# A change to a kernel

A Trainium2 kernel in Tile for eight cores. Each change is traced through the code before it is run; then its result is given, and at the end why.

## The inputs

From the reference program:

~~~python
kernel_name = 'mk_prb_d1_jaxref_r8_4b669b'
~~~

The reference program's inputs, by name, type and shape, before any split over the cores:

~~~text
L0_attn_x: bfloat16 [16, 512, 128]
L0_attn_W_qkv: bfloat16 [128, 3072]
L0_attn_b_qkv: bfloat16 [3072]
L0_attn_W_out: bfloat16 [1024, 128]
L0_attn_b_out: bfloat16 [128]
L0_ffn_wqkv: bfloat16 [2, 128, 1536]
L0_ffn_q_scale: bfloat16 [2, 64]
L0_ffn_k_scale: bfloat16 [2, 64]
L0_ffn_wo: bfloat16 [2, 512, 128]
L0_ffn_ln_g: bfloat16 [2, 128]
L0_ffn_ln_b: bfloat16 [2, 128]
L0_ffn_w1: bfloat16 [2, 128, 682]
L0_ffn_b1: bfloat16 [2, 682]
L0_ffn_w2: bfloat16 [2, 341, 128]
L0_ffn_b2: bfloat16 [2, 128]
~~~

## The kernel

This version passes the check below.

~~~python
import numpy as np
import ml_dtypes
import concourse.bass as bass
from concourse import mybir
BF = mybir.dt.bfloat16
F32 = mybir.dt.float32
ACT = mybir.ActivationFunctionType
ALU = mybir.AluOpType
def input_shard_spec():
    return {"L0_attn_x": (("core_a", "core_b", "hbm"), None, None)}
def _tables():
    D, n, win = 64, 512, 64
    half = np.arange(0, D, 2, dtype=np.float64)
    inv = 1.0 / 10000.0 ** (half / D)
    t = np.arange(n, dtype=np.float64)
    fr = t[:, None] * inv[None, :]
    fr = np.concatenate([fr, fr], -1)
    base = (half + 0.4 * D) / (1.4 * D)
    sc = base[None, :] ** ((t - n // 2) / float(win // 2))[:, None]
    sc = np.concatenate([sc, sc], -1)
    sign = np.where(np.arange(D) < D // 2, -1.0, 1.0)[None, :]
    cos, sin = np.cos(fr), np.sin(fr) * sign
    tabs = [cos * sc, sin * sc, cos / sc, sin / sc]
    out = np.stack([np.concatenate([a.T, a.T], 0) for a in tabs], 1)
    return np.ascontiguousarray(out.astype(np.float32)).astype(ml_dtypes.bfloat16)
def _consts():
    ident = np.eye(128)
    cent = np.eye(128) - 1.0 / 128
    mean = np.full((128, 128), 1.0 / 128)
    sel = np.zeros((128, 8, 128))
    for hp in range(8):
        sel[:64, hp, 2 * hp] = 1
        sel[64:, hp, 2 * hp + 1] = 1
    out = np.concatenate([ident, cent, mean, sel.reshape(128, 1024)], 1)
    return np.ascontiguousarray(out.astype(np.float32)).astype(ml_dtypes.bfloat16)
def kernel(tc, ins, outs):
    nc = tc.nc
    V, A, G, P, S = nc.vector, nc.scalar, nc.gpsimd, nc.tensor, nc.sync
    x_d = ins["L0_attn_x"]
    out_d = outs[0]
    tab_d = nc.inline_tensor(_tables(), name="rot_tables")
    con_d = nc.inline_tensor(_consts(), name="consts")
    from contextlib import ExitStack
    with ExitStack() as es:
        es.enter_context(nc.allow_non_contiguous_dma("layouts"))
        es.enter_context(nc.allow_low_precision("bf16"))
        cp = es.enter_context(tc.tile_pool(name="const", bufs=1))
        wk = es.enter_context(tc.tile_pool(name="work", bufs=2))
        ps = es.enter_context(tc.tile_pool(name="psum", bufs=1, space=bass.MemoryType.PSUM))
        dp = es.enter_context(tc.tile_pool(name="dram", bufs=1, space=bass.MemoryType.DRAM))
        def ct(shape, name, dt=BF):
            return cp.tile(shape, dt, name=name)
        x_sb = ct([128, 8, 128], "x_sb")
        S.dma_start(out=x_sb[:], in_=x_d[:, :, :].rearrange("b (k p) c -> p (b k) c", p=128))
        con = ct([128, 11 * 128], "con")
        S.dma_start(out=con[:], in_=con_d[:, :])
        ident, cent, meanm = con[:, 0:128], con[:, 128:256], con[:, 256:384]
        sel = con[:, 384:].rearrange("p (h m) -> p h m", h=8)
        wf = []
        for l in range(2):
            w = ct([128, 1536], f"wqkv{l}")
            wf.append(w)
        S.dma_start(out=wf[0][:], in_=ins["L0_ffn_wqkv"][0, :, :])
        tab = wk.tile([128, 4, 512], BF, name="tab", tag="act", bufs=2)
        S.dma_start(out=tab[:], in_=tab_d[:, :, :])
        sc = ct([128, 2, 4], "sc")
        for i, nm in enumerate(("L0_ffn_q_scale", "L0_ffn_k_scale")):
            src = ins[nm]
            for hf in range(2):
                for q in range(2):
                    b0 = hf * 64 + q * 32
                    S.dma_start(out=sc[b0:b0 + 32, :, 2 * i:2 * i + 1],
                                in_=src[:, q * 32:q * 32 + 32].rearrange("l (d o) -> d l o", o=1))
                    S.dma_start(out=sc[b0:b0 + 32, :, 2 * i + 1:2 * i + 2],
                                in_=src[:, (1 - q) * 32:(1 - q) * 32 + 32].rearrange("l (d o) -> d l o", o=1))
        wqkv = ct([128, 3072], "wqkv_m")
        S.dma_start(out=wqkv[:, 0:2048], in_=ins["L0_attn_W_qkv"][:, 0:2048])
        S.dma_start(out=wqkv[:, 2048:], in_=ins["L0_attn_W_qkv"][:, 2048:])
        bq = ct([128, 8], "bq")
        S.dma_start(out=bq[:], in_=ins["L0_attn_b_qkv"][0:1024].rearrange("(h p) -> p h", p=128))
        bv = ct([128, 8], "bv")
        S.dma_start(out=bv[:], in_=ins["L0_attn_b_qkv"][2048:3072].rearrange("(h p) -> p h", p=128))
        bo = ct([128, 1], "bo")
        S.dma_start(out=bo[:], in_=ins["L0_attn_b_out"][:].rearrange("(p o) -> p o", o=1))
        wo = [ct([128, 4, 128], f"wo{l}") for l in range(2)]
        S.dma_start(out=wo[0][:], in_=ins["L0_ffn_wo"][0, :, :].rearrange("(h p) c -> p h c", p=128))
        w1 = [ct([128, 682], f"w1_{l}") for l in range(2)]
        S.dma_start(out=w1[0][:], in_=ins["L0_ffn_w1"][0, :, :])
        lng = ct([128, 2], "lng")
        lnb = ct([128, 2], "lnb")
        b2 = ct([128, 2], "b2")
        S.dma_start(out=lng[:], in_=ins["L0_ffn_ln_g"][:, :].rearrange("l p -> p l"))
        S.dma_start(out=lnb[:], in_=ins["L0_ffn_ln_b"][:, :].rearrange("l p -> p l"))
        S.dma_start(out=b2[:], in_=ins["L0_ffn_b2"][:, :].rearrange("l p -> p l"))
        FB = [(0, 114), (114, 114), (228, 113)]
        b1 = [ct([114, 6], f"b1_{l}") for l in range(2)]
        w2 = [ct([114, 3, 128], f"w2_{l}") for l in range(2)]
        def load_ffn(l):
            for j, (o, n) in enumerate(FB):
                for g in range(2):
                    S.dma_start(out=b1[l][0:n, 2 * j + g:2 * j + g + 1],
                                in_=ins["L0_ffn_b1"][l, g * 341 + o:g * 341 + o + n].rearrange("(p o) -> p o", o=1))
                S.dma_start(out=w2[l][0:n, j, :], in_=ins["L0_ffn_w2"][l, o:o + n, :])
        load_ffn(0)
        S.dma_start(out=wf[1][:], in_=ins["L0_ffn_wqkv"][1, :, :])
        wout = ct([128, 8, 128], "wout")
        S.dma_start(out=wout[:], in_=ins["L0_attn_W_out"][:, :].rearrange("(h p) c -> p h c", p=128))
        S.dma_start(out=wo[1][:], in_=ins["L0_ffn_wo"][1, :, :].rearrange("(h p) c -> p h c", p=128))
        S.dma_start(out=w1[1][:], in_=ins["L0_ffn_w1"][1, :, :])
        load_ffn(1)
        eps = ct([128, 1], "eps", F32)
        V.memset(eps[:], 1e-5)
        wrot = []
        for l in range(2):
            wr = ct([128, 1024], f"wrot{l}")
            sv = wf[l][:, 0:1024].rearrange("p (h t d) -> p h t d", t=2, d=32)
            dv = wr[:, :].rearrange("p (h t d) -> p h t d", t=2, d=32)
            G.tensor_copy(out=dv[:, :, 0, :], in_=sv[:, :, 1, :])
            G.tensor_copy(out=dv[:, :, 1, :], in_=sv[:, :, 0, :])
            wrot.append(wr)
        scf = ct([128, 2, 4], "scf", F32)
        V.tensor_copy(out=scf[:], in_=sc[:])
        ltab = []
        for l in range(2):
            t = ct([128, 4, 512], f"ltab{l}")
            for i in range(4):
                V.tensor_scalar(out=t[:, i, :], in0=tab[:, i, :], scalar1=scf[:, l, i:i + 1], scalar2=None, op0=ALU.mult)
            ltab.append(t)
        fvec = ct([128, 8], "fvec", F32)
        V.tensor_copy(out=fvec[:, 0:2], in_=lng[:])
        V.tensor_copy(out=fvec[:, 2:4], in_=lnb[:])
        V.tensor_copy(out=fvec[:, 4:6], in_=b2[:])
        bqf = ct([128, 8], "bqf", F32)
        V.tensor_copy(out=bqf[:], in_=bq[:])
        b1f = []
        for l in range(2):
            t = ct([114, 6], f"b1f{l}", F32)
            V.memset(t[:], 0.0)
            for j, (o, n) in enumerate(FB):
                V.tensor_copy(out=t[0:n, 2 * j:2 * j + 2], in_=b1[l][0:n, 2 * j:2 * j + 2])
            b1f.append(t)
        xnT = ct([128, 2, 512], "xnT")
        xT = [xnT, ct([128, 2, 512], "xT1", F32)]
        hT = ct([128, 2, 512], "hT")
        st = ct([128, 8, 6], "st", F32)
        mv = ct([128, 8, 2], "mv", F32)
        rs = ct([128, 8], "rs", F32)
        xn = wk.tile([128, 8, 128], BF, name="xn", tag="otm", bufs=1)
        for k in range(8):
            V.bn_stats(out=st[:, k, :], in_=x_sb[:, k, :])
            V.bn_aggr(out=mv[:, k, :], in_=st[:, k, :])
        A.preload_act_table_set("natural_log_exp_and_others")
        A.activation(out=rs[:], in_=mv[:, :, 1], func=ACT.Ln, bias=eps[:])
        A.activation(out=rs[:], in_=rs[:], func=ACT.Exp, scale=-0.5)
        for k in range(8):
            V.tensor_scalar(out=xn[:, k, :], in0=x_sb[:, k, :], scalar1=mv[:, k, 0:1], scalar2=rs[:, k:k + 1],
                            op0=ALU.subtract, op1=ALU.mult)
        G.memset(hT[64:128, :, 0:1], 0.0)
        for b in range(2):
            tp = ps.tile([128, 512], BF, name="tp", tag="f0", bufs=2)
            for k in range(4):
                P.transpose(tp[:, k * 128:(k + 1) * 128], xn[:, 4 * b + k, :], ident)
            V.tensor_copy(out=xnT[:, b, :], in_=tp[:])
            V.tensor_copy(out=hT[0:64, b, :], in_=tp[0:64, :])
            V.tensor_copy(out=hT[64:128, b, 1:512], in_=tp[64:128, 0:511])
        va_l = [ct([128, 4, 8, 65], f"va_l{b}") for b in range(2)]
        va_m = [wk.tile([128, 4, 16, 65], BF, name="va_m", bufs=1)] * 2
        for t in va_l + va_m[:1]:
            G.memset(t[:, :, :, 64:65], 1.0)
        va_s = [ct([128, 4, 520], f"va_s{b}") for b in range(2)]
        for t in va_s:
            G.memset(t[0:64, 0, :], 0.0)
        qk = [[ct([128, 576], f"qk{b}_{j}") for j in range(8)] for b in range(2)]
        for b in range(2):
            for j in range(4, 8):
                G.memset(qk[b][j][:, 0:64], 0.0)
        rdr = [[dp.tile([16, 512], BF, name=f"rdr{l}{b}") for b in range(2)] for l in range(2)]
        cnt = [0]
        cur = [0]
        def f_tile(shape, name, dt=F32):
            return ps.tile(shape, dt, name=name, tag=f"f{cur[0]}", bufs=2)
        def m_tile(shape, name, dt=F32):
            return ps.tile(shape, dt, name=name, tag="m", bufs=2)
        def s_tile(name):
            return ps.tile([128, 512], F32, name=name, tag="s", bufs=2)
        nosync = mybir.DependencyInfo(mybir.DependencyClass.NoSync, mybir.DependencyReason.DATA)
        fence = {"since": [], "last": None}
        def actx(*a, **k):
            ins = A.activation(*a, **k).ins
            if fence["last"] is not None:
                tc.add_manual_dep(ins, fence["last"], nosync, reason="act table order")
            fence["since"].append(ins.name)
            return ins
        def gelu_begin():
            fence["block"] = []
        def gelu(**k):
            ins = A.activation(func=ACT.Gelu, **k).ins
            for nm in (fence["since"] if not fence["block"] else fence["block"][-1:]):
                tc.add_manual_dep(ins, nm, nosync, reason="act table order")
            fence["block"].append(ins.name)
        def gelu_end():
            pre = A.preload_act_table_set("natural_log_exp_and_others").ins
            tc.add_manual_dep(pre, fence["block"][-1], nosync, reason="act table order")
            fence["last"] = pre.name
            fence["since"] = []
        hT1 = ct([128, 2, 512], "hT1")
        G.memset(hT1[64:128, :, 0:1], 0.0)
        fin = []
        mine = ct([128, 8, 128], "mine")
        FBN = FB
        def qk_stage(l, b, hin):
            for k in range(4):
                vp = f_tile([128, 512], "vp")
                P.matmul(vp[:], hin[:, b, k * 128:(k + 1) * 128], wf[l][:, 1024:1536], start=True, stop=True)
                actx(out=va_l[b][:, k, :, 0:64], in_=vp[:].rearrange("p (h d) -> p h d", d=64), func=ACT.Copy)
                if k % 2:
                    yield 1.0
            vflat = va_l[b][:].rearrange("p k h d -> p k (h d)")
            S.dma_start(out=va_s[b][0:64, 1:4, :], in_=vflat[64:128, 0:3, :])
            S.dma_start(out=va_s[b][64:128, :, :], in_=vflat[0:64, :, :])
            sqs = []
            trs = []
            for j in range(8):
                pa = f_tile([128, 512], "pa")
                P.matmul(pa[:], wf[l][:, j * 128:(j + 1) * 128], hin[:, b, :], start=True, stop=True)
                pb = f_tile([128, 512], "pb")
                P.matmul(pb[:], wrot[l][:, j * 128:(j + 1) * 128], hin[:, b, :], start=True, stop=True)
                sq = wk.tile([128, 512], BF, name=f"sq{b}", bufs=8)
                actx(out=sq[:], in_=pa[:], func=ACT.Square)
                sqs.append(sq)
                ti = 0 if j < 4 else 2
                t1 = wk.tile([128, 512], BF, name="t1", bufs=3)
                t2 = wk.tile([128, 512], BF, name="t2", bufs=3)
                V.tensor_tensor(out=t1[:], in0=pa[:], in1=ltab[l][:, ti, :], op=ALU.mult)
                V.tensor_tensor(out=t2[:], in0=pb[:], in1=ltab[l][:, ti + 1, :], op=ALU.mult)
                t3 = qk[b][j][:, 0:512] if j < 4 else qk[b][j][:, 64:576]
                G.tensor_tensor(out=t3, in0=t1[:], in1=t2[:], op=ALU.add)
                trs.append(t3)
                yield 1.3
            ss = f_tile([128, 512], "ss")
            for j in range(8):
                P.matmul(ss[:], sel[:, j, :], sqs[j][:], start=(j == 0), stop=(j == 7))
            ssc = wk.tile([16, 512], F32, name="ssc", bufs=2)
            V.tensor_scalar(out=ssc[:], in0=ss[0:16, :], scalar1=1e-24, scalar2=None, op0=ALU.max)
            actx(out=ssc[:], in_=ssc[:], func=ACT.Ln)
            rr = wk.tile([16, 512], BF, name="rr", bufs=2)
            actx(out=rr[:], in_=ssc[:], func=ACT.Exp, scale=-0.5)
            S.dma_start(out=rdr[l][b][:, :], in_=rr[:])
            rb = wk.tile([128, 8, 512], BF, name="rb", bufs=1)
            for hf in range(2):
                src = rdr[l][b][:, :].rearrange("(j t) n -> t j n", t=2)[hf:hf + 1, :, :]
                S.dma_start(out=rb[hf * 64:(hf + 1) * 64, :, :], in_=src.to_broadcast([64, 8, 512]))
            yield 2.0
            for j in (0, 4, 1, 5, 2, 6, 3, 7):
                V.tensor_tensor(out=trs[j], in0=trs[j], in1=rb[:, j, :], op=ALU.mult)
                if j >= 4:
                    yield 0.7
        def attn_stage(l, b, xin):
            otok = wk.tile([128, 4, 8, 64], BF, name="otok", bufs=2)
            def scores(hp):
                pt = wk.tile([128, 2, 512], BF, name="ptl", bufs=3)
                sp = [f_tile([128, 512], f"sl{i}") for i in range(2)]
                for w in range(8):
                    for i in range(2):
                        pr = slice(i * 64, (i + 1) * 64)
                        P.matmul(sp[i][:, w * 64:(w + 1) * 64], qk[b][4 + hp][pr, w * 64:w * 64 + 128],
                                 qk[b][hp][pr, w * 64:(w + 1) * 64], start=True, stop=True)
                for i in range(2):
                    actx(out=pt[:, i, :], in_=sp[i][:], func=ACT.Exp, scale=8.0)
                pv = pt[:].rearrange("p i (w q) -> p i w q", q=64)
                G.affine_select(out=pv[64:128], in_=pv[64:128], pattern=[[0, 2], [0, 8], [1, 64]], compare_op=ALU.is_ge,
                                fill=0.0, base=0, channel_multiplier=-1)
                G.affine_select(out=pv[0:64], in_=pv[0:64], pattern=[[0, 2], [0, 8], [-1, 64]], compare_op=ALU.is_ge,
                                fill=0.0, base=0, channel_multiplier=1)
                G.memset(pv[0:64, :, 0, :], 0.0)
                return pv
            def values(hp, pv):
                for i in range(2):
                    h = 2 * hp + i
                    op = f_tile([128, 4, 65], "opl")
                    for m in range(4):
                        vv = va_s[b][:, m, h * 65:(h + 1) * 65]
                        P.matmul(op[0:64, m, :], pv[:, i, 2 * m, :], vv, start=True, stop=True)
                        P.matmul(op[64:128, m, :], pv[:, i, 2 * m + 1, :], va_l[b][:, m, h, :], start=True, stop=True)
                    rl = wk.tile([128, 4], F32, name="rl", bufs=4)
                    V.reciprocal(out=rl[:], in_=op[:, :, 64])
                    V.tensor_tensor(out=otok[:, :, h, :], in0=op[:, :, 0:64],
                                    in1=rl[:].unsqueeze(2).to_broadcast([128, 4, 64]), op=ALU.mult)
            pvs = []
            for hp in range(4):
                pvs.append(scores(hp))
                yield 1.2
                if hp:
                    values(hp - 1, pvs[hp - 1])
                    yield 1.0
            values(3, pvs[3])
            yield 1.0
            oT = wk.tile([128, 4, 512], BF, name="oT", bufs=2)
            for qb in range(4):
                tp = f_tile([128, 4, 128], "tpl", BF)
                for hp in range(4):
                    P.transpose(tp[:, hp, :], otok[:, qb, 2 * hp:2 * hp + 2, :].rearrange("p h d -> p (h d)"), ident)
                V.tensor_copy(out=oT[:, :, qb * 128:(qb + 1) * 128], in_=tp[:])
            yield 1.5
            wp = f_tile([128, 512], "wp")
            for hp in range(4):
                P.matmul(wp[:], wo[l][:, hp, :], oT[:, hp, :], start=(hp == 0), stop=(hp == 3))
            x1 = wk.tile([128, 512], F32, name="x1", bufs=2)
            V.tensor_tensor(out=x1[:], in0=wp[:], in1=xin[:, b, :], op=ALU.add)
            h2 = wk.tile([128, 512], BF, name="h2", bufs=2)
            G.memset(h2[64:128, 0:1], 0.0)
            V.tensor_copy(out=h2[0:64, :], in_=x1[0:64, :])
            G.tensor_copy(out=h2[64:128, 1:512], in_=x1[64:128, 0:511])
            hc = f_tile([128, 512], "hc")
            P.matmul(hc[:], cent, h2[:], start=True, stop=True)
            sq2 = wk.tile([128, 512], BF, name="sq2", bufs=2)
            actx(out=sq2[:], in_=hc[:], func=ACT.Square)
            vr = f_tile([128, 512], "vr")
            P.matmul(vr[:], meanm, sq2[:], start=True, stop=True)
            lr = wk.tile([128, 512], F32, name="lr", bufs=1)
            actx(out=lr[:], in_=vr[:], func=ACT.Ln, bias=eps[:])
            actx(out=lr[:], in_=lr[:], func=ACT.Exp, scale=-0.5)
            hn = wk.tile([128, 512], BF, name="hn", bufs=2)
            V.tensor_tensor(out=hn[:], in0=hc[:], in1=lr[:], op=ALU.mult)
            V.tensor_scalar(out=hn[:], in0=hn[:], scalar1=fvec[:, l:l + 1], scalar2=fvec[:, 2 + l:3 + l],
                            op0=ALU.mult, op1=ALU.add)
            state[(l, b)] = (x1, hn)
            yield 4.0
        state = {}
        def mlp_stage(l, b):
            x1, hn = state[(l, b)]
            act = wk.tile([114, 3, 512], BF, name="act", bufs=2)
            for j, (o, n) in enumerate(FB):
                gp = f_tile([128, 512], "gp")
                P.matmul(gp[0:n, :], w1[l][:, 341 + o:341 + o + n], hn[:], start=True, stop=True)
                ge = wk.tile([128, 512], BF, name="ge", bufs=3)
                gelu(out=ge[0:n, :], in_=gp[0:n, :], bias=b1f[l][0:n, 2 * j + 1:2 * j + 2])
                ap_ = f_tile([128, 512], "ap_")
                P.matmul(ap_[0:n, :], w1[l][:, o:o + n], hn[:], start=True, stop=True)
                V.scalar_tensor_tensor(out=act[0:n, j, :], in0=ap_[0:n, :], scalar=b1f[l][0:n, 2 * j:2 * j + 1],
                                       in1=ge[0:n, :], op0=ALU.add, op1=ALU.mult)
            return act
        def mlp_out(l, b, act):
            x1, hn = state[(l, b)]
            if l == 0:
                yp = f_tile([128, 512], "yp")
                for j, (o, n) in enumerate(FB):
                    P.matmul(yp[:], w2[l][0:n, j, :], act[0:n, j, :], start=(j == 0), stop=(j == 2))
                V.scalar_tensor_tensor(out=xT[1][:, b, :], in0=yp[:], scalar=fvec[:, 4:5], in1=x1[:],
                                       op0=ALU.add, op1=ALU.add)
                V.tensor_copy(out=hT1[0:64, b, :], in_=xT[1][0:64, b, :])
                G.tensor_copy(out=hT1[64:128, b, 1:512], in_=xT[1][64:128, b, 0:511])
            else:
                xb = wk.tile([128, 512], BF, name="xb", bufs=2)
                V.tensor_scalar(out=xb[:], in0=x1[:], scalar1=fvec[:, 6:7], scalar2=None, op0=ALU.add)
                fin.append((b, xb, act))
        def finish(b, xb, act):
            cur[0] = b
            yp = f_tile([128, 4, 128], "yfin")
            for k in range(4):
                P.matmul(yp[:, k, :], xb[:, k * 128:(k + 1) * 128], ident, start=True, stop=False)
                for j, (o, n) in enumerate(FB):
                    P.matmul(yp[:, k, :], act[0:n, j, k * 128:(k + 1) * 128], w2[1][0:n, j, :], start=False, stop=(j == 2))
            V.tensor_tensor(out=mine[:, 4 * b:4 * b + 4, :], in0=yp[:], in1=ypart[:, 4 * b:4 * b + 4, :], op=ALU.add)
        def ffn(b):
            for l in range(2):
                yield from qk_stage(l, b, hT if l == 0 else hT1)
                yield from attn_stage(l, b, xT[l])
                gelu_begin()
                act = mlp_stage(l, b)
                gelu_end()
                mlp_out(l, b, act)
                yield 4.0
        ypart = ct([128, 8, 128], "ypart", F32)
        SOFF = {0: 0, 1: 512, 3: 896, 2: 1024}
        def mha():
            for b in range(2):
                for k in range(4):
                    for hh in range(2):
                        vp = m_tile([128, 512], "vpm")
                        P.matmul(vp[:], xnT[:, b, k * 128:(k + 1) * 128], wqkv[:, 2048 + hh * 512:2048 + (hh + 1) * 512],
                                 start=True, stop=True)
                        actx(out=va_m[b][:, k, hh * 8:(hh + 1) * 8, 0:64], in_=vp[:].rearrange("p (h d) -> p h d", d=64),
                             func=ACT.Copy)
                    yield 1.0
                otm = wk.tile([128, 4, 16, 64], BF, name="otm", bufs=1)
                for hp in range(8):
                    qp = m_tile([128, 512], "qp")
                    P.matmul(qp[:], wqkv[:, hp * 128:(hp + 1) * 128], xnT[:, b, :], start=True, stop=True)
                    qs = wk.tile([128, 512], BF, name="qs", bufs=3)
                    V.tensor_scalar(out=qs[:], in0=qp[:], scalar1=bqf[:, hp:hp + 1], scalar2=None, op0=ALU.add)
                    kp = m_tile([128, 512], "kp")
                    P.matmul(kp[:], wqkv[:, 1024 + hp * 128:1024 + (hp + 1) * 128], xnT[:, b, :], start=True, stop=True)
                    ks = wk.tile([128, 512], BF, name="ks", bufs=3)
                    actx(out=ks[:], in_=kp[:], func=ACT.Copy)
                    yield 0.8
                    pt = wk.tile([128, 2, 1280], BF, name="ptm", bufs=2)
                    for u in range(3):
                        kbs = [(0, 0, 512)] if u == 0 else [(1, 0, 384), (3, 384, 128)] if u == 1 else [(2, 0, 256)]
                        w = 256 if u == 2 else 512
                        sp = [s_tile(f"sm{i}") for i in range(2)]
                        for kb, off, n in kbs:
                            for i in range(2):
                                pr = slice(i * 64, (i + 1) * 64)
                                P.matmul(sp[i][:, off:off + n], ks[pr, kb * 128:(kb + 1) * 128], qs[pr, kb * 128:512],
                                         start=True, stop=True)
                        for i in range(2):
                            actx(out=pt[:, i, u * 512:u * 512 + w], in_=sp[i][:, 0:w], func=ACT.Exp, scale=0.125)
                        for kb, off, n in kbs:
                            dv = pt[:, :, u * 512 + off:u * 512 + off + 128]
                            G.affine_select(out=dv, in_=dv, pattern=[[0, 2], [1, 128]], compare_op=ALU.is_ge,
                                            fill=0.0, base=0, channel_multiplier=-1)
                        yield 0.8
                    for i in range(2):
                        h = 2 * hp + i
                        op = m_tile([128, 4, 65], "opm")
                        for qb in range(4):
                            for kb in range(qb + 1):
                                o = SOFF[kb] + (qb - kb) * 128
                                P.matmul(op[:, qb, :], pt[:, i, o:o + 128], va_m[b][:, kb, h, :], start=(kb == 0), stop=(kb == qb))
                        rl = wk.tile([128, 4], F32, name="rlm", bufs=4)
                        V.reciprocal(out=rl[:], in_=op[:, :, 64])
                        V.tensor_tensor(out=otm[:, :, h, :], in0=op[:, :, 0:64],
                                        in1=rl[:].unsqueeze(2).to_broadcast([128, 4, 64]), op=ALU.mult)
                        yield 0.5
                yp = None
                for qb in range(4):
                    tp = m_tile([128, 8, 128], "tpm", BF)
                    for hp in range(8):
                        P.transpose(tp[:, hp, :], otm[:, qb, 2 * hp:2 * hp + 2, :].rearrange("p h d -> p (h d)"), ident)
                    oT = wk.tile([128, 8, 128], BF, name="oTm", bufs=2)
                    V.tensor_copy(out=oT[:], in_=tp[:])
                    yp = m_tile([128, 128], "ym")
                    for hp in range(8):
                        P.matmul(yp[:], oT[:, hp, :], wout[:, hp, :], start=(hp == 0), stop=(hp == 7))
                    V.tensor_tensor(out=ypart[:, 4 * b + qb, :], in0=yp[:], in1=x_sb[:, 4 * b + qb, :], op=ALU.add)
                    yield 1.2
        def weave(*gens):
            live = [[t0, g, sc, i] for i, (g, t0, sc) in enumerate(gens)]
            while live:
                e = min(live, key=lambda e: e[0])
                cur[0] = e[3]
                try:
                    e[0] += next(e[1]) * e[2]
                except StopIteration:
                    live.remove(e)
        bp = m_tile([128, 1], "bp")
        for hp in range(8):
            P.matmul(bp[:], wout[:, hp, :], bv[:, hp:hp + 1], start=(hp == 0), stop=(hp == 7))
        V.tensor_tensor(out=fvec[:, 6:7], in0=bp[:], in1=bo[:], op=ALU.add)
        V.tensor_tensor(out=fvec[:, 6:7], in0=fvec[:, 6:7], in1=fvec[:, 5:6], op=ALU.add)
        weave((ffn(0), 0.0, 1.0), (ffn(1), 10.0, 1.0), (mha(), 0.0, 0.85))
        for a in fin:
            finish(*a)
        every = dp.tile([128, 8, 1024], BF, name="every")
        with tc.collective(replica_groups=[list(range(8))], shared_outs=[every[:]], sems=1) as cc:
            (recv,) = cc.sems
            cc.remote_dma_broadcast_einops(every[:], mine[:].rearrange("p k c -> p (k c)"), remote_sem=recv, repeat="R p f -> S p R f")
            cc.wait_inc(recv, 16, acquire=[every[:]])
        for r in range(8):
            S.dma_start(out=out_d[2 * r:2 * r + 2, :, :].rearrange("b (k p) c -> p (b k) c", p=128),
                        in_=every[:, r, :].rearrange("p (k c) -> p k c", c=128))
~~~

## The check

Each version is built for the chip and then run in the instruction-level simulator with its race detector on. The run must end, and the outputs must be finite and agree with the reference within bounds. A version can fail by a data race, a semaphore race, a deadlock, NaN or inf, wrong values, a read of memory that it has not written, or a refusal by the build. The simulator fills memory that was never written with NaN and refuses most reads of bytes that still belong to an earlier tile. Tile gives a tile its slot at its first write; tiles of one tag take their slots in the order in which the code first writes them, while other ready work may be reordered; a deadlock over slots is found when the kernel is built.

## Change 1, to the kernel above

~~~diff
--- before.py
+++ after.py
@@ -51,94 +51,97 @@
         def ct(shape, name, dt=BF):
             return cp.tile(shape, dt, name=name)
         x_sb = ct([128, 8, 128], "x_sb")
-        S.dma_start(out=x_sb[:], in_=x_d[:, :, :].rearrange("b (k p) c -> p (b k) c", p=128))
+        for b in range(2):
+            S.dma_start(out=x_sb[:, 4 * b:4 * b + 4, :], in_=x_d[b, :, :].rearrange("(k p) c -> p k c", p=128))
         con = ct([128, 11 * 128], "con")
-        S.dma_start(out=con[:], in_=con_d[:, :])
+        S.dma_start(out=con[:, 0:128], in_=con_d[:, 0:128])
         ident, cent, meanm = con[:, 0:128], con[:, 128:256], con[:, 256:384]
         sel = con[:, 384:].rearrange("p (h m) -> p h m", h=8)
-        wf = []
-        for l in range(2):
-            w = ct([128, 1536], f"wqkv{l}")
-            wf.append(w)
+        wf = [ct([128, 1536], f"wqkv{l}") for l in range(2)]
         S.dma_start(out=wf[0][:], in_=ins["L0_ffn_wqkv"][0, :, :])
-        tab = wk.tile([128, 4, 512], BF, name="tab", tag="act", bufs=2)
+        scr = ct([4, 4, 32], "scr")
+        S.dma_start(out=scr[0:2, 0:2, :], in_=ins["L0_ffn_q_scale"][:, :].rearrange("l (t d) -> l t d", t=2))
+        S.dma_start(out=scr[2:4, 0:2, :], in_=ins["L0_ffn_k_scale"][:, :].rearrange("l (t d) -> l t d", t=2))
+        wqkv = ct([128, 3072], "wqkv_m")
+        S.dma_start(out=wqkv[:, 2048:], in_=ins["L0_attn_W_qkv"][:, 2048:])
+        tab = wk.tile([128, 4, 512], BF, name="tab", tag="oT", bufs=2)
         S.dma_start(out=tab[:], in_=tab_d[:, :, :])
-        sc = ct([128, 2, 4], "sc")
-        for i, nm in enumerate(("L0_ffn_q_scale", "L0_ffn_k_scale")):
-            src = ins[nm]
-            for hf in range(2):
-                for q in range(2):
-                    b0 = hf * 64 + q * 32
-                    S.dma_start(out=sc[b0:b0 + 32, :, 2 * i:2 * i + 1],
-                                in_=src[:, q * 32:q * 32 + 32].rearrange("l (d o) -> d l o", o=1))
-                    S.dma_start(out=sc[b0:b0 + 32, :, 2 * i + 1:2 * i + 2],
-                                in_=src[:, (1 - q) * 32:(1 - q) * 32 + 32].rearrange("l (d o) -> d l o", o=1))
-        wqkv = ct([128, 3072], "wqkv_m")
+        vrow = ct([23, 128], "vrow")
+        S.dma_start(out=vrow[0:8, :], in_=ins["L0_attn_b_qkv"][0:1024].rearrange("(h p) -> h p", p=128))
+        S.dma_start(out=vrow[8:16, :], in_=ins["L0_attn_b_qkv"][2048:3072].rearrange("(h p) -> h p", p=128))
+        S.dma_start(out=vrow[16:17, :], in_=ins["L0_attn_b_out"][:].rearrange("(o p) -> o p", o=1))
+        S.dma_start(out=vrow[17:19, :], in_=ins["L0_ffn_ln_g"][:, :])
+        S.dma_start(out=vrow[19:21, :], in_=ins["L0_ffn_ln_b"][:, :])
+        S.dma_start(out=vrow[21:23, :], in_=ins["L0_ffn_b2"][:, :])
         S.dma_start(out=wqkv[:, 0:2048], in_=ins["L0_attn_W_qkv"][:, 0:2048])
-        S.dma_start(out=wqkv[:, 2048:], in_=ins["L0_attn_W_qkv"][:, 2048:])
-        bq = ct([128, 8], "bq")
-        S.dma_start(out=bq[:], in_=ins["L0_attn_b_qkv"][0:1024].rearrange("(h p) -> p h", p=128))
-        bv = ct([128, 8], "bv")
-        S.dma_start(out=bv[:], in_=ins["L0_attn_b_qkv"][2048:3072].rearrange("(h p) -> p h", p=128))
-        bo = ct([128, 1], "bo")
-        S.dma_start(out=bo[:], in_=ins["L0_attn_b_out"][:].rearrange("(p o) -> p o", o=1))
+        S.dma_start(out=con[:, 128:], in_=con_d[:, 128:])
         wo = [ct([128, 4, 128], f"wo{l}") for l in range(2)]
-        S.dma_start(out=wo[0][:], in_=ins["L0_ffn_wo"][0, :, :].rearrange("(h p) c -> p h c", p=128))
         w1 = [ct([128, 682], f"w1_{l}") for l in range(2)]
-        S.dma_start(out=w1[0][:], in_=ins["L0_ffn_w1"][0, :, :])
-        lng = ct([128, 2], "lng")
-        lnb = ct([128, 2], "lnb")
-        b2 = ct([128, 2], "b2")
-        S.dma_start(out=lng[:], in_=ins["L0_ffn_ln_g"][:, :].rearrange("l p -> p l"))
-        S.dma_start(out=lnb[:], in_=ins["L0_ffn_ln_b"][:, :].rearrange("l p -> p l"))
-        S.dma_start(out=b2[:], in_=ins["L0_ffn_b2"][:, :].rearrange("l p -> p l"))
         FB = [(0, 114), (114, 114), (228, 113)]
-        b1 = [ct([114, 6], f"b1_{l}") for l in range(2)]
+        b1r = ct([2, 682], "b1r")
+        S.dma_start(out=b1r[:], in_=ins["L0_ffn_b1"][:, :])
         w2 = [ct([114, 3, 128], f"w2_{l}") for l in range(2)]
+        wout = ct([128, 8, 128], "wout")
+        x_res = ct([128, 2, 512], "x_res")
         def load_ffn(l):
-            for j, (o, n) in enumerate(FB):
-                for g in range(2):
-                    S.dma_start(out=b1[l][0:n, 2 * j + g:2 * j + g + 1],
-                                in_=ins["L0_ffn_b1"][l, g * 341 + o:g * 341 + o + n].rearrange("(p o) -> p o", o=1))
-                S.dma_start(out=w2[l][0:n, j, :], in_=ins["L0_ffn_w2"][l, o:o + n, :])
+            S.dma_start(out=wo[l][:], in_=ins["L0_ffn_wo"][l, :, :].rearrange("(h p) c -> p h c", p=128))
+            S.dma_start(out=w1[l][:], in_=ins["L0_ffn_w1"][l, :, :])
+            S.dma_start(out=w2[l][:, 0:2, :], in_=ins["L0_ffn_w2"][l, 0:228, :].rearrange("(j p) c -> p j c", p=114))
+            S.dma_start(out=w2[l][0:113, 2, :], in_=ins["L0_ffn_w2"][l, 228:341, :])
         load_ffn(0)
         S.dma_start(out=wf[1][:], in_=ins["L0_ffn_wqkv"][1, :, :])
-        wout = ct([128, 8, 128], "wout")
         S.dma_start(out=wout[:], in_=ins["L0_attn_W_out"][:, :].rearrange("(h p) c -> p h c", p=128))
-        S.dma_start(out=wo[1][:], in_=ins["L0_ffn_wo"][1, :, :].rearrange("(h p) c -> p h c", p=128))
-        S.dma_start(out=w1[1][:], in_=ins["L0_ffn_w1"][1, :, :])
+        S.dma_start(out=x_res[:], in_=x_d[:, :, :].rearrange("b (p k) c -> p b (k c)", k=4))
         load_ffn(1)
         eps = ct([128, 1], "eps", F32)
         V.memset(eps[:], 1e-5)
+        def prep_scales():
+            rep = ct([4, 2, 2, 2, 32], "screp")
+            for hf in range(2):
+                V.tensor_copy(out=rep[:, 0, hf, :, :], in_=scr[:, 0:2, :])
+                V.tensor_copy(out=rep[:, 1, hf, 0, :], in_=scr[:, 1, :])
+                V.tensor_copy(out=rep[:, 1, hf, 1, :], in_=scr[:, 0, :])
+            sp_ = ps.tile([128, 2, 4], F32, name="scp", tag="m", bufs=2)
+            for q in range(2):
+                P.matmul(sp_[:, q, :], rep[:, q, :, :, :].rearrange("p h t d -> p (h t d)"), ident[0:4, 0:4],
+                         start=True, stop=True)
+            scf = ct([128, 2, 4], "scf", F32)
+            V.tensor_copy(out=scf[:], in_=sp_[:])
+            for l in range(2):
+                t = ct([128, 4, 512], f"ltab{l}")
+                for i in range(4):
+                    col = 2 * (i // 2) + l
+                    V.tensor_scalar(out=t[:, i, :], in0=tab[:, i, :], scalar1=scf[:, i % 2, col:col + 1], scalar2=None, op0=ALU.mult)
+                ltab.append(t)
+        ltab = []
         wrot = []
-        for l in range(2):
+        def prep_wrot(l, eng):
             wr = ct([128, 1024], f"wrot{l}")
             sv = wf[l][:, 0:1024].rearrange("p (h t d) -> p h t d", t=2, d=32)
             dv = wr[:, :].rearrange("p (h t d) -> p h t d", t=2, d=32)
-            G.tensor_copy(out=dv[:, :, 0, :], in_=sv[:, :, 1, :])
-            G.tensor_copy(out=dv[:, :, 1, :], in_=sv[:, :, 0, :])
+            eng.tensor_copy(out=dv[:, :, 0, :], in_=sv[:, :, 1, :])
+            eng.tensor_copy(out=dv[:, :, 1, :], in_=sv[:, :, 0, :])
             wrot.append(wr)
-        scf = ct([128, 2, 4], "scf", F32)
-        V.tensor_copy(out=scf[:], in_=sc[:])
-        ltab = []
-        for l in range(2):
-            t = ct([128, 4, 512], f"ltab{l}")
-            for i in range(4):
-                V.tensor_scalar(out=t[:, i, :], in0=tab[:, i, :], scalar1=scf[:, l, i:i + 1], scalar2=None, op0=ALU.mult)
-            ltab.append(t)
-        fvec = ct([128, 8], "fvec", F32)
-        V.tensor_copy(out=fvec[:, 0:2], in_=lng[:])
-        V.tensor_copy(out=fvec[:, 2:4], in_=lnb[:])
-        V.tensor_copy(out=fvec[:, 4:6], in_=b2[:])
-        bqf = ct([128, 8], "bqf", F32)
-        V.tensor_copy(out=bqf[:], in_=bq[:])
-        b1f = []
-        for l in range(2):
-            t = ct([114, 6], f"b1f{l}", F32)
-            V.memset(t[:], 0.0)
+        fvec = ct([128, 24], "fvec", F32)
+        bvb = ct([128, 8], "bvb")
+        b1f = [ct([114, 6], f"b1f{l}", F32) for l in range(2)]
+        def prep_vecs():
+            vp = ps.tile([128, 24], BF, name="vecp", tag="m", bufs=2)
+            P.transpose(vp[:, 0:23], vrow[:, :], ident[0:23, 0:23])
+            V.tensor_copy(out=fvec[:, 0:23], in_=vp[:, 0:23])
+            V.tensor_copy(out=bvb[:], in_=vp[:, 8:16])
+            bp1 = ps.tile([114, 6, 2], BF, name="b1p", tag="m", bufs=2)
             for j, (o, n) in enumerate(FB):
-                V.tensor_copy(out=t[0:n, 2 * j:2 * j + 2], in_=b1[l][0:n, 2 * j:2 * j + 2])
-            b1f.append(t)
+                for g in range(2):
+                    P.transpose(bp1[0:n, 2 * j + g, :], b1r[:, g * 341 + o:g * 341 + o + n], ident[0:2, 0:2])
+            for l in range(2):
+                V.tensor_copy(out=b1f[l][:, 0:4], in_=bp1[:, 0:4, l])
+                V.tensor_copy(out=b1f[l][0:113, 4:6], in_=bp1[0:113, 4:6, l])
+            bp = ps.tile([128, 1], F32, name="bp", tag="m", bufs=2)
+            for hp in range(8):
+                P.matmul(bp[:], wout[:, hp, :], bvb[:, hp:hp + 1], start=(hp == 0), stop=(hp == 7))
+            V.tensor_tensor(out=fvec[:, 23:24], in0=bp[:], in1=fvec[:, 16:17], op=ALU.add)
+            V.tensor_tensor(out=fvec[:, 23:24], in0=fvec[:, 23:24], in1=fvec[:, 22:23], op=ALU.add)
         xnT = ct([128, 2, 512], "xnT")
         xT = [xnT, ct([128, 2, 512], "xT1", F32)]
         hT = ct([128, 2, 512], "hT")
@@ -146,23 +149,26 @@
         mv = ct([128, 8, 2], "mv", F32)
         rs = ct([128, 8], "rs", F32)
         xn = wk.tile([128, 8, 128], BF, name="xn", tag="otm", bufs=1)
-        for k in range(8):
-            V.bn_stats(out=st[:, k, :], in_=x_sb[:, k, :])
-            V.bn_aggr(out=mv[:, k, :], in_=st[:, k, :])
         A.preload_act_table_set("natural_log_exp_and_others")
-        A.activation(out=rs[:], in_=mv[:, :, 1], func=ACT.Ln, bias=eps[:])
-        A.activation(out=rs[:], in_=rs[:], func=ACT.Exp, scale=-0.5)
-        for k in range(8):
-            V.tensor_scalar(out=xn[:, k, :], in0=x_sb[:, k, :], scalar1=mv[:, k, 0:1], scalar2=rs[:, k:k + 1],
-                            op0=ALU.subtract, op1=ALU.mult)
         G.memset(hT[64:128, :, 0:1], 0.0)
         for b in range(2):
-            tp = ps.tile([128, 512], BF, name="tp", tag="f0", bufs=2)
-            for k in range(4):
-                P.transpose(tp[:, k * 128:(k + 1) * 128], xn[:, 4 * b + k, :], ident)
-            V.tensor_copy(out=xnT[:, b, :], in_=tp[:])
+            sl = slice(4 * b, 4 * b + 4)
+            for k in range(4 * b, 4 * b + 4):
+                V.bn_stats(out=st[:, k, :], in_=x_sb[:, k, :])
+                V.bn_aggr(out=mv[:, k, :], in_=st[:, k, :])
+            A.activation(out=rs[:, sl], in_=mv[:, sl, 1], func=ACT.Ln, bias=eps[:])
+            A.activation(out=rs[:, sl], in_=rs[:, sl], func=ACT.Exp, scale=-0.5)
+            tp = ps.tile([128, 512], BF, name="tp", tag=f"f{b}", bufs=2)
+            for k in range(4 * b, 4 * b + 4):
+                V.tensor_scalar(out=xn[:, k, :], in0=x_sb[:, k, :], scalar1=mv[:, k, 0:1], scalar2=rs[:, k:k + 1],
+                                op0=ALU.subtract, op1=ALU.mult)
+                P.transpose(tp[:, (k % 4) * 128:(k % 4 + 1) * 128], xn[:, k, :], ident)
             V.tensor_copy(out=hT[0:64, b, :], in_=tp[0:64, :])
             V.tensor_copy(out=hT[64:128, b, 1:512], in_=tp[64:128, 0:511])
+            A.copy(out=xnT[:, b, :], in_=tp[:])
+            if b == 0:
+                prep_scales()
+                prep_wrot(0, G)
         va_l = [ct([128, 4, 8, 65], f"va_l{b}") for b in range(2)]
         va_m = [wk.tile([128, 4, 16, 65], BF, name="va_m", bufs=1)] * 2
         for t in va_l + va_m[:1]:
@@ -206,7 +212,8 @@
         hT1 = ct([128, 2, 512], "hT1")
         G.memset(hT1[64:128, :, 0:1], 0.0)
         fin = []
-        mine = ct([128, 8, 128], "mine")
+        mine = [ct([128, 512], f"mine{b}") for b in range(2)]
+        every = [dp.tile([128, 8, 512], BF, name=f"every{b}") for b in range(2)]
         FBN = FB
         def qk_stage(l, b, hin):
             for k in range(4):
@@ -225,7 +232,7 @@
                 P.matmul(pa[:], wf[l][:, j * 128:(j + 1) * 128], hin[:, b, :], start=True, stop=True)
                 pb = f_tile([128, 512], "pb")
                 P.matmul(pb[:], wrot[l][:, j * 128:(j + 1) * 128], hin[:, b, :], start=True, stop=True)
-                sq = wk.tile([128, 512], BF, name=f"sq{b}", bufs=8)
+                sq = wk.tile([128, 512], BF, name=f"sq{b}", bufs=6)
                 actx(out=sq[:], in_=pa[:], func=ACT.Square)
                 sqs.append(sq)
                 ti = 0 if j < 4 else 2
@@ -258,7 +265,7 @@
         def attn_stage(l, b, xin):
             otok = wk.tile([128, 4, 8, 64], BF, name="otok", bufs=2)
             def scores(hp):
-                pt = wk.tile([128, 2, 512], BF, name="ptl", bufs=3)
+                pt = wk.tile([128, 2, 512], BF, name="ptl", bufs=2)
                 sp = [f_tile([128, 512], f"sl{i}") for i in range(2)]
                 for w in range(8):
                     for i in range(2):
@@ -295,7 +302,7 @@
                     yield 1.0
             values(3, pvs[3])
             yield 1.0
-            oT = wk.tile([128, 4, 512], BF, name="oT", bufs=2)
+            oT = wk.tile([128, 4, 512], BF, name="oT", tag="oT", bufs=2)
             for qb in range(4):
                 tp = f_tile([128, 4, 128], "tpl", BF)
                 for hp in range(4):
@@ -322,7 +329,7 @@
             actx(out=lr[:], in_=lr[:], func=ACT.Exp, scale=-0.5)
             hn = wk.tile([128, 512], BF, name="hn", bufs=2)
             V.tensor_tensor(out=hn[:], in0=hc[:], in1=lr[:], op=ALU.mult)
-            V.tensor_scalar(out=hn[:], in0=hn[:], scalar1=fvec[:, l:l + 1], scalar2=fvec[:, 2 + l:3 + l],
+            V.tensor_scalar(out=hn[:], in0=hn[:], scalar1=fvec[:, 17 + l:18 + l], scalar2=fvec[:, 19 + l:20 + l],
                             op0=ALU.mult, op1=ALU.add)
             state[(l, b)] = (x1, hn)
             yield 4.0
@@ -346,22 +353,22 @@
                 yp = f_tile([128, 512], "yp")
                 for j, (o, n) in enumerate(FB):
                     P.matmul(yp[:], w2[l][0:n, j, :], act[0:n, j, :], start=(j == 0), stop=(j == 2))
-                V.scalar_tensor_tensor(out=xT[1][:, b, :], in0=yp[:], scalar=fvec[:, 4:5], in1=x1[:],
+                V.scalar_tensor_tensor(out=xT[1][:, b, :], in0=yp[:], scalar=fvec[:, 21:22], in1=x1[:],
                                        op0=ALU.add, op1=ALU.add)
                 V.tensor_copy(out=hT1[0:64, b, :], in_=xT[1][0:64, b, :])
                 G.tensor_copy(out=hT1[64:128, b, 1:512], in_=xT[1][64:128, b, 0:511])
             else:
                 xb = wk.tile([128, 512], BF, name="xb", bufs=2)
-                V.tensor_scalar(out=xb[:], in0=x1[:], scalar1=fvec[:, 6:7], scalar2=None, op0=ALU.add)
+                V.tensor_scalar(out=xb[:], in0=x1[:], scalar1=fvec[:, 23:24], scalar2=None, op0=ALU.add)
                 fin.append((b, xb, act))
         def finish(b, xb, act):
             cur[0] = b
             yp = f_tile([128, 4, 128], "yfin")
             for k in range(4):
-                P.matmul(yp[:, k, :], xb[:, k * 128:(k + 1) * 128], ident, start=True, stop=False)
+                P.matmul(yp[:, k, :], xb[:, k::4], ident, start=True, stop=False)
                 for j, (o, n) in enumerate(FB):
-                    P.matmul(yp[:, k, :], act[0:n, j, k * 128:(k + 1) * 128], w2[1][0:n, j, :], start=False, stop=(j == 2))
-            V.tensor_tensor(out=mine[:, 4 * b:4 * b + 4, :], in0=yp[:], in1=ypart[:, 4 * b:4 * b + 4, :], op=ALU.add)
+                    P.matmul(yp[:, k, :], act[0:n, j, k::4], w2[1][0:n, j, :], start=False, stop=(j == 2))
+            V.tensor_tensor(out=mine[b][:].rearrange("p (k c) -> p k c", k=4), in0=yp[:], in1=ypart[:, 4 * b:4 * b + 4, :], op=ALU.add)
         def ffn(b):
             for l in range(2):
                 yield from qk_stage(l, b, hT if l == 0 else hT1)
@@ -384,16 +391,36 @@
                              func=ACT.Copy)
                     yield 1.0
                 otm = wk.tile([128, 4, 16, 64], BF, name="otm", bufs=1)
-                for hp in range(8):
+                def proj(hp):
                     qp = m_tile([128, 512], "qp")
                     P.matmul(qp[:], wqkv[:, hp * 128:(hp + 1) * 128], xnT[:, b, :], start=True, stop=True)
                     qs = wk.tile([128, 512], BF, name="qs", bufs=3)
-                    V.tensor_scalar(out=qs[:], in0=qp[:], scalar1=bqf[:, hp:hp + 1], scalar2=None, op0=ALU.add)
+                    V.tensor_scalar(out=qs[:], in0=qp[:], scalar1=fvec[:, hp:hp + 1], scalar2=None, op0=ALU.add)
                     kp = m_tile([128, 512], "kp")
                     P.matmul(kp[:], wqkv[:, 1024 + hp * 128:1024 + (hp + 1) * 128], xnT[:, b, :], start=True, stop=True)
                     ks = wk.tile([128, 512], BF, name="ks", bufs=3)
-                    actx(out=ks[:], in_=kp[:], func=ACT.Copy)
-                    yield 0.8
+                    if hp % 2:
+                        actx(out=ks[:], in_=kp[:], func=ACT.Copy)
+                    else:
+                        V.tensor_copy(out=ks[:], in_=kp[:])
+                    return qs, ks
+                def values(hp, pt):
+                    for i in range(2):
+                        h = 2 * hp + i
+                        op = m_tile([128, 4, 65], "opm")
+                        for qb in range(4):
+                            for kb in range(qb + 1):
+                                o = SOFF[kb] + (qb - kb) * 128
+                                P.matmul(op[:, qb, :], pt[:, i, o:o + 128], va_m[b][:, kb, h, :], start=(kb == 0), stop=(kb == qb))
+                        rl = wk.tile([128, 4], F32, name="rlm", bufs=4)
+                        V.reciprocal(out=rl[:], in_=op[:, :, 64])
+                        V.tensor_tensor(out=otm[:, :, h, :], in0=op[:, :, 0:64],
+                                        in1=rl[:].unsqueeze(2).to_broadcast([128, 4, 64]), op=ALU.mult)
+                qk_cur = proj(0)
+                pt_prev = None
+                yield 0.8
+                for hp in range(8):
+                    qs, ks = qk_cur
                     pt = wk.tile([128, 2, 1280], BF, name="ptm", bufs=2)
                     for u in range(3):
                         kbs = [(0, 0, 512)] if u == 0 else [(1, 0, 384), (3, 384, 128)] if u == 1 else [(2, 0, 256)]
@@ -410,31 +437,28 @@
                             dv = pt[:, :, u * 512 + off:u * 512 + off + 128]
                             G.affine_select(out=dv, in_=dv, pattern=[[0, 2], [1, 128]], compare_op=ALU.is_ge,
                                             fill=0.0, base=0, channel_multiplier=-1)
-                        yield 0.8
-                    for i in range(2):
-                        h = 2 * hp + i
-                        op = m_tile([128, 4, 65], "opm")
-                        for qb in range(4):
-                            for kb in range(qb + 1):
-                                o = SOFF[kb] + (qb - kb) * 128
-                                P.matmul(op[:, qb, :], pt[:, i, o:o + 128], va_m[b][:, kb, h, :], start=(kb == 0), stop=(kb == qb))
-                        rl = wk.tile([128, 4], F32, name="rlm", bufs=4)
-                        V.reciprocal(out=rl[:], in_=op[:, :, 64])
-                        V.tensor_tensor(out=otm[:, :, h, :], in0=op[:, :, 0:64],
-                                        in1=rl[:].unsqueeze(2).to_broadcast([128, 4, 64]), op=ALU.mult)
-                        yield 0.5
-                yp = None
+                        if u == 0 and hp < 7:
+                            qk_cur = proj(hp + 1)
+                        yield 1.1
+                    if pt_prev is not None:
+                        values(hp - 1, pt_prev)
+                        yield 1.3
+                    pt_prev = pt
+                values(7, pt_prev)
+                yield 1.0
+                oT = wk.tile([128, 8, 512], BF, name="oTm", bufs=1)
                 for qb in range(4):
                     tp = m_tile([128, 8, 128], "tpm", BF)
                     for hp in range(8):
                         P.transpose(tp[:, hp, :], otm[:, qb, 2 * hp:2 * hp + 2, :].rearrange("p h d -> p (h d)"), ident)
-                    oT = wk.tile([128, 8, 128], BF, name="oTm", bufs=2)
-                    V.tensor_copy(out=oT[:], in_=tp[:])
-                    yp = m_tile([128, 128], "ym")
+                    V.tensor_copy(out=oT[:, :, qb * 128:(qb + 1) * 128], in_=tp[:])
+                    yield 0.9
+                yp = m_tile([128, 4, 128], "ym")
+                for k in range(4):
                     for hp in range(8):
-                        P.matmul(yp[:], oT[:, hp, :], wout[:, hp, :], start=(hp == 0), stop=(hp == 7))
-                    V.tensor_tensor(out=ypart[:, 4 * b + qb, :], in0=yp[:], in1=x_sb[:, 4 * b + qb, :], op=ALU.add)
-                    yield 1.2
+                        P.matmul(yp[:, k, :], oT[:, hp, k::4], wout[:, hp, :], start=(hp == 0), stop=(hp == 7))
+                V.tensor_tensor(out=ypart[:, 4 * b:4 * b + 4, :], in0=yp[:], in1=x_res[:, b, :].rearrange("p (k c) -> p k c", k=4), op=ALU.add)
+                yield 2.0
         def weave(*gens):
             live = [[t0, g, sc, i] for i, (g, t0, sc) in enumerate(gens)]
             while live:
@@ -444,19 +468,16 @@
                     e[0] += next(e[1]) * e[2]
                 except StopIteration:
                     live.remove(e)
-        bp = m_tile([128, 1], "bp")
-        for hp in range(8):
-            P.matmul(bp[:], wout[:, hp, :], bv[:, hp:hp + 1], start=(hp == 0), stop=(hp == 7))
-        V.tensor_tensor(out=fvec[:, 6:7], in0=bp[:], in1=bo[:], op=ALU.add)
-        V.tensor_tensor(out=fvec[:, 6:7], in0=fvec[:, 6:7], in1=fvec[:, 5:6], op=ALU.add)
+        prep_vecs()
+        prep_wrot(1, G)
         weave((ffn(0), 0.0, 1.0), (ffn(1), 10.0, 1.0), (mha(), 0.0, 0.85))
         for a in fin:
             finish(*a)
-        every = dp.tile([128, 8, 1024], BF, name="every")
-        with tc.collective(replica_groups=[list(range(8))], shared_outs=[every[:]], sems=1) as cc:
-            (recv,) = cc.sems
-            cc.remote_dma_broadcast_einops(every[:], mine[:].rearrange("p k c -> p (k c)"), remote_sem=recv, repeat="R p f -> S p R f")
-            cc.wait_inc(recv, 16, acquire=[every[:]])
-        for r in range(8):
-            S.dma_start(out=out_d[2 * r:2 * r + 2, :, :].rearrange("b (k p) c -> p (b k) c", p=128),
-                        in_=every[:, r, :].rearrange("p (k c) -> p k c", c=128))
+        with tc.collective(replica_groups=[list(range(8))], shared_outs=[e[:] for e in every], sems=2) as cc:
+            for b in range(2):
+                cc.remote_dma_broadcast_einops(every[b][:], mine[b][:], remote_sem=cc.sems[b], repeat="R p f -> S p R f")
+            for b in range(2):
+                cc.wait_inc(cc.sems[b], 16, acquire=[every[b][:]])
+                for r4 in range(2):
+                    S.dma_start(out=out_d[b + 8 * r4:b + 8 * r4 + 7:2, :, :].rearrange("r (p k) c -> p r (k c)", k=4),
+                                in_=every[b][:, 4 * r4:4 * r4 + 4, :])
~~~

### Trace

**Step 1. Hunks in order.**
- Loads: `x_sb` in two DMAs; `con` split into columns 0:128 and 128:; new row tiles `scr` [4,4,32], `vrow` [23,128], `b1r` [2,682]; `tab` moves from tag "act" to "oT"; `w2` in two DMAs per layer; new `x_res` [128,2,512].
- - `prep_scales`, `prep_vecs`: small PE transposes and matmuls into PSUM tag "m"; `prep_wrot`: the GpSimd copies, now in a helper; `fvec` becomes 24 columns; `bvb` is new.
- Prologue: the norm is done per batch, `tp` uses tag `f{b}`, and `xnT` is written by `A.copy`.
- `mine` and `every` become lists per batch.
- `sq{b}` goes from bufs 8 to 6, and `ptl` from bufs 3 to 2; `oT` gets an explicit tag.
- `fvec` columns are renumbered; `finish` slices `k::4`.
- mha: `proj` and `values` helpers, values one head pair late, `oTm` [128,8,512] with bufs 1, one `ym` of [128,4,128].
- Tail: two semaphores, two broadcasts, four output DMAs.

**Step 2. Scale tables.** Does `scf[:, i % 2, col]` pick the right scale? Rows of `scr` are q layer 0, q layer 1, k layer 0, k layer 1. `rep[:, 0]` holds the halves in order and `rep[:, 1]` swaps them. The matmul with `ident[0:4, 0:4]` gives [128,4], one column per row. For i=0, l=1: col 1, straight q, layer 1. For i=3, l=0: col 2, swapped k, layer 0. These match the old `sc` columns. `scr[:, 2:4]` is never written, but only columns 0 and 1 are read. The two matmuls share a bank with `start=True` each; neither accumulates later, and clearing bits leaves data alone.

**Step 3. Vectors.** `vrow` rows are 0-7 bq, 8-15 bv, 16 bo, 17-18 g, 19-20 b, 21-22 b2, all 23 written by DMA. The readers use `fvec[:, hp]`, `17 + l`, `19 + l`, `21:22`, and `23` built from 16 and 22. All agree. The transpose writes 23 two-byte elements; the Trainium skill's PSUM page says an odd count zeroes the following half-word, which here is column 23 of the 24-wide `vp`, never read. The `b1p` transposes write two elements on a 4-byte boundary. Block 2 has 113 partitions and is read as `bp1[0:113, 4:6, l]`; gelu reads `b1f[l][0:n, ...]`, so partition 113 of those columns stays unread.

**Step 4. Prologue.** For b=0, k runs 0..3, with `(k % 4) * 128` covering 0..511; for b=1, k runs 4..7. `rs[:, sl]` is written before use. PSUM tags f0, f1, m and s at two each make eight banks. `ltab` and `wrot` are filled before the weave, as `prep_wrot(1, G)` precedes it. This closes.

**Step 5. The `sq{b}` ring.** `sq = wk.tile([128, 512], BF, name=f"sq{b}", bufs=6)` is allocated in `for j in range(8)`, and each is kept in `sqs`. The only reader is after the loop: `P.matmul(ss[:], sel[:, j, :], sqs[j][:], ...)` for j=0..7. Can eight tiles pass through six slots? Trip j=0 takes slot 0, and j=5 takes slot 5. At j=6 the Square needs a slot, and the first to be freed is that of `sqs[0]`, which is free after the first `ss` matmul.

Could that matmul be pulled ahead? It needs only `sqs[0]`, `sel` and a slot for `ss`. But `ss = f_tile(...)` is of tag f{b}, bufs 2, and tiles of one tag get first written in code order: pa6, pb6, pa7, pb7, ss. So `ss` comes after pa7 and pb7.

Take batch 0. With pa6 and pb6 holding the two banks of f0, pa7 needs pa6's slot. pa6 is read by the Square into sq6 and by `V.tensor_tensor(out=t1[:], in0=pa[:], ...)`. Its release depends on all accessors, the Square among them. The chain is thus:
- Square j=6 waits for the release of `sqs[0]`;
- that waits for `ss` matmul 0;
- `ss` waits for pa7 and pb7 to get their slots first;
- pa7 waits for the release of pa6;
- pa6's release waits for Square j=6.

That is a closed cycle.

**Step 6. Can anything break the cycle?** Could pb6's bank serve pa7? pb6 is released after the t2 multiply, so pa7 might take pb6's bank while pa6 stays held. Then step 5's link needs correcting: pa7 may be written, and its Square j=7 also lacks an sq slot, so pa7 stays held. Now both banks belong to pa6 and pa7. pb7 is next in the tag and must wait for one of them; `ss` stands behind pb7. The cycle stands by either route. The other batch uses tags `sq1` and f1, and mha uses m and s, so neither can free a slot. The old count of 8 let all Squares finish before `ss`. If both names shared one tag, sixteen tiles would contend for six slots, which is worse.

**Step 7. `ptl` at 2.** `scores(hp)` followed by `values(hp - 1)`: at hp=2 the live tiles are pt1 and pt2, as values(0) came after scores(1) in code and needs no later score. f-tag order is sl(2) after the opl tiles of values(0). No cycle.

**Step 8. mha rings.** `ptm` bufs 2: at hp=2, pt0 was consumed by values(0) at the end of trip 1. `qs` and `ks` hold at most two of three. In tag m, qp(hp+1), kp(hp+1) and then opm are each evacuated by V or A. `oTm` bufs 1 is reused in batch 1 after batch 0's `ym` matmuls. No cycle.

**Step 9. Token layout and tail.** `k::4` puts token 4p+k on partition p, and `x_res` uses "(p k)", which matches; output rows are "(p k)" too. For b=1, r4=1 the slice 9:16:2 gives 9, 11, 13, 15, which is 2r+b for r=4..7. Each broadcast has its own semaphore and its own wait of 16.

**Step 10. Order `tab` and `oT`.** `tab` takes one of two "oT" slots, and its readers in `prep_scales` need nothing from attention. It is released early. Space: `sq`, `ptl` and the act slots shrink by some 8 KiB per partition while `x_res`, `oTm` and the row tiles grow by roughly that much, so no refusal is evident.

**Step 11. Weighing.** The layout, table and tail changes hold. The six-slot `sq{b}` ring, needing eight live tiles behind an in-order two-bank PSUM tag, closes on itself in the first `qk_stage` on every schedule. The forecast is a deadlock over slots, found while the kernel is built.

Verdict before the run: it deadlocks (chance of passing: 3 in 100).

### Result

The version deadlocked.

~~~text
concourse.bass_interp.DeadlockException: Deadlock detected!
Tile h2_2526 (needed by I-2527, InstMemset from kernel.py::318) is waiting for a slot of tag 'h2' (without tag= or offset=, a tile's tag is its name) of pool 'work' (bufs=2); all of that tag's slots are held by h2_1211, h2_1639.
Tile pa_613 (needed by I-614, InstMatmult from kernel.py::232) is waiting for a slot of tag 'f1' of pool 'psum' (bufs=2); all of that tag's slots are held by pa_577, pb_579.
Tile sq0_519 (needed by I-520, InstActivation from kernel.py::195) is waiting for a slot of tag 'sq0' (without tag= or offset=, a tile's tag is its name) of pool 'work' (bufs=6); all of that tag's slots are held by sq0_344, sq0_361, sq0_397, sq0_418, sq0_452, sq0_473.
Tile pb_556 (needed by I-557, InstMatmult from kernel.py::234) is waiting for a slot of tag 'f0' of pool 'psum' (bufs=2); all of that tag's slots are held by pa_515, pa_554.
Tile tpm_1542 (needed by I-1543, InstMatmult from kernel.py::453) is waiting for a slot of tag 'm' of pool 'psum' (bufs=2); all of that tag's slots are held by opm_1489, opm_1503.
If the tiles on a line above must be live at the same time, raise bufs= for their tag or give some of them another tag.
Core 0, ins I-523, InstTensorTensor from kernel.py::241 deadlocked waiting for instruction I-520, InstActivation from kernel.py::195 to complete in instruction I-523
Core 0, ins I-525, InstTensorTensor from kernel.py::244 deadlocked waiting for instruction I-523, InstTensorTensor from kernel.py::241 to complete in instruction I-525
Core 0, ins I-559, InstActivation from kernel.py::195 deadlocked waiting for instruction I-520, InstActivation from kernel.py::195 to start in instruction I-559
Core 0, ins I-562, InstTensorTensor from kernel.py::241 deadlocked waiting for instruction I-559, InstActivation from kernel.py::195 to complete in instruction I-562
[cut]
~~~

## Why change 1 failed

Another version passed the same check. Against the failing version (the hunks that bear on the fault; 2 others are left out):

~~~diff
--- before.py
+++ after.py
@@ -232,7 +232,7 @@
                 P.matmul(pa[:], wf[l][:, j * 128:(j + 1) * 128], hin[:, b, :], start=True, stop=True)
                 pb = f_tile([128, 512], "pb")
                 P.matmul(pb[:], wrot[l][:, j * 128:(j + 1) * 128], hin[:, b, :], start=True, stop=True)
-                sq = wk.tile([128, 512], BF, name=f"sq{b}", bufs=6)
+                sq = wk.tile([128, 512], BF, name=f"sq{b}", bufs=5)
                 actx(out=sq[:], in_=pa[:], func=ACT.Square)
                 sqs.append(sq)
                 ti = 0 if j < 4 else 2
@@ -244,15 +244,17 @@
                 G.tensor_tensor(out=t3, in0=t1[:], in1=t2[:], op=ALU.add)
                 trs.append(t3)
                 yield 1.3
-            ss = f_tile([128, 512], "ss")
-            for j in range(8):
-                P.matmul(ss[:], sel[:, j, :], sqs[j][:], start=(j == 0), stop=(j == 7))
-            ssc = wk.tile([16, 512], F32, name="ssc", bufs=2)
-            V.tensor_scalar(out=ssc[:], in0=ss[0:16, :], scalar1=1e-24, scalar2=None, op0=ALU.max)
+                if j % 4 == 3:
+                    if j == 3:
+                        ssc = wk.tile([8, 2, 512], F32, name="ssc", bufs=1)
+                    ss = f_tile([128, 512], "ss")
+                    for i in range(4):
+                        P.matmul(ss[:], sel[:, i, :], sqs[j - 3 + i][:], start=(i == 0), stop=(i == 3))
+                    V.tensor_scalar(out=ssc[:, j // 4, :], in0=ss[0:8, :], scalar1=1e-24, scalar2=None, op0=ALU.max)
             actx(out=ssc[:], in_=ssc[:], func=ACT.Ln)
-            rr = wk.tile([16, 512], BF, name="rr", bufs=2)
+            rr = wk.tile([8, 2, 512], BF, name="rr", bufs=1)
             actx(out=rr[:], in_=ssc[:], func=ACT.Exp, scale=-0.5)
-            S.dma_start(out=rdr[l][b][:, :], in_=rr[:])
+            S.dma_start(out=rdr[l][b][:, :].rearrange("(g r) n -> r g n", g=2), in_=rr[:])
             rb = wk.tile([128, 8, 512], BF, name="rb", bufs=1)
             for hf in range(2):
                 src = rdr[l][b][:, :].rearrange("(j t) n -> t j n", t=2)[hf:hf + 1, :, :]
~~~

The cause is `sq = wk.tile([128, 512], BF, name=f"sq{b}", bufs=6)` while all eight Square results stay live: `sqs[j]` is read only by the `ss` matmuls after `for j in range(8)`.

The message shows the state in batch 0. All six `sq0` slots are held, and `sq0_519`, the j=6 tile, waits, so Square I-520 cannot start. The j=6 t1 multiply I-523 waits for I-520, so `pa_515` keeps a bank of `f0`. `pa_554`, the j=7 tile, has the other, and its Square I-559 waits for I-520 to start. `pb_556` therefore gets no bank. `ss` shares tag `f0` and is first written after it, so the matmuls that would free `sq0` slots never come. The stalls of `f1`, `m` and `h2` are likely knock-on waits.

The rule is in the checker's description: slots come at first write, in code order within a tag. The earlier `bufs=8` gave every Square a slot before `ss`.

The repair cures it: under `if j % 4 == 3` the `ss` matmuls consume four squares and free them before later `pa` tiles, so at most four must be live and `bufs=5` suffices.

On a chip. The build stops while the instructions are being ordered, so no program exists and nothing reaches a chip.

The trace in hindsight. The cause was reached rightly. Steps 5 and 6 decided it: eight squares, six slots, and `ss` queued behind pb7 in a two-bank tag. One link in step 5 is false: "pa7 needs pa6's slot". `pa_554` already held the bank that pb6 had freed, next to `pa_515`; the tile that waits is `pb_556`. Step 6 made that correction and named the exact end state. The other numbers recount: eight PSUM banks, slice 9, 11, 13, 15, and about 8 KiB both shrunk and grown. The result settles the doubt whether another bank could break the cycle. The values, layout and tail in steps 2, 3 and 9 were not run in this version, as the build stopped first. No step rested on left-out lines.

To carry over. When `bufs` of a tag is lowered, count the tiles that must stay live until their last reader, and check whether that reader's own output waits, in its tag's order, behind tiles whose release needs the missing slot.
